# A change to a kernel

A Trainium2 kernel in raw Bass for eight cores. Each change is traced through the code before it is run; then its result is given, and at the end why.

## The inputs

From the reference program:

~~~python
kernel_name = 'mk_seq_postln_d1_jaxref_2048_bb01e1'
def setup_inputs(seed: int = 0):
    np.random.seed(seed)
    _w = jnp.asarray
    def _L0_attn_setup():
        import jax, jax.numpy as jnp
        import numpy as np
        D_MODEL = 2048
        N_HEADS = 16
        HEAD_DIM = D_MODEL // N_HEADS
        WINDOW = 256
        G = 16
        LN_EPS = 1e-05
        def _sparse_mask(T, dtype=jnp.float32):
            i = jnp.arange(T)[:, None]
            j = jnp.arange(T)[None, :]
            band = (j <= i) & (j >= i - WINDOW + 1)
            neg = jnp.array(-jnp.inf, dtype)
            mask = jnp.full((G + T, G + T), neg, dtype)
            mask = mask.at[:G, :].set(0.0)
            mask = mask.at[:, :G].set(0.0)
            mask = mask.at[G:, G:].set(jnp.where(band, jnp.array(0.0, dtype), neg))
            return mask
        key = jax.random.key(seed)
        ks = jax.random.split(key, 6)
        B, T, D = (2, 2048, D_MODEL)
        s = 1.0 / np.sqrt(D)
        return {'x': jax.random.normal(ks[0], (B, T, D), jnp.float32), 'global_tokens': jax.random.normal(ks[1], (1, G, D), jnp.float32) * 0.02, 'ln_scale': jnp.ones((D,), jnp.float32), 'ln_bias': jnp.zeros((D,), jnp.float32), 'Wq': jax.random.normal(ks[2], (D, D), jnp.float32) * s, 'Wk': jax.random.normal(ks[3], (D, D), jnp.float32) * s, 'Wv': jax.random.normal(ks[4], (D, D), jnp.float32) * s, 'Wo': jax.random.normal(ks[5], (D, D), jnp.float32) * s}
    _L0_attn_in = _L0_attn_setup()
    def _L0_ffn_setup():
        import jax, jax.numpy as jnp
        import numpy as np
        DIM = 2048
        HID = 5632
        ZERO_POINT = 128.0
        def _qlinear(x, wq, scale):
            W = (wq.astype(jnp.float32) - ZERO_POINT) * scale[:, None]
            return jnp.einsum('bsd,hd->bsh', x, W)
        key = jax.random.key(seed)
        ks = jax.random.split(key, 7)
        B, S = (4, 2048)
        sg = jax.random.uniform(ks[1], (HID,)) * (0.02 / np.sqrt(DIM)) + 0.0001
        su = jax.random.uniform(ks[3], (HID,)) * (0.02 / np.sqrt(DIM)) + 0.0001
        sd = jax.random.uniform(ks[5], (DIM,)) * (0.02 / np.sqrt(HID)) + 0.0001
        return {'x': jax.random.normal(ks[0], (B, S, DIM), dtype=jnp.float32), 'wq_gate': jax.random.randint(ks[2], (HID, DIM), 0, 256, dtype=jnp.int32), 's_gate': sg, 'wq_up': jax.random.randint(ks[4], (HID, DIM), 0, 256, dtype=jnp.int32), 's_up': su, 'wq_down': jax.random.randint(ks[6], (DIM, HID), 0, 256, dtype=jnp.int32), 's_down': sd}
    _L0_ffn_in = _L0_ffn_setup()
    _d = {
        "L0_attn_x": _L0_attn_in["x"],
        "L0_attn_global_tokens": _L0_attn_in["global_tokens"],
        "L0_attn_ln_scale": _L0_attn_in["ln_scale"],
        "L0_attn_ln_bias": _L0_attn_in["ln_bias"],
        "L0_attn_Wq": _L0_attn_in["Wq"],
        "L0_attn_Wk": _L0_attn_in["Wk"],
        "L0_attn_Wv": _L0_attn_in["Wv"],
        "L0_attn_Wo": _L0_attn_in["Wo"],
        "L0_ffn_wq_gate": _L0_ffn_in["wq_gate"],
        "L0_ffn_s_gate": _L0_ffn_in["s_gate"],
        "L0_ffn_wq_up": _L0_ffn_in["wq_up"],
        "L0_ffn_s_up": _L0_ffn_in["s_up"],
        "L0_ffn_wq_down": _L0_ffn_in["wq_down"],
        "L0_ffn_s_down": _L0_ffn_in["s_down"],
    }
    _x0 = _d["L0_attn_x"]
    _d["L0_attn_x"] = jax.random.normal(jax.random.fold_in(jax.random.key(seed), 1), (8, 2048, 2048), dtype=_x0.dtype)
    del _x0
    return _d
~~~

## The kernel

This version passes the check below. Parts that the changes do not touch are left out, as marked.

~~~python
import numpy as np
import ml_dtypes
import concourse.bass as bass
import concourse.mybir as mybir
from concourse.bass_utils import run_bass_kernel_spmd
F32 = mybir.dt.float32
BF16 = mybir.dt.bfloat16
I32 = mybir.dt.int32
I16 = mybir.dt.int16
AX = mybir.AxisListType
AF = mybir.ActivationFunctionType
ALU = mybir.AluOpType
bfdt = ml_dtypes.bfloat16
D = 2048
T = 2048
NH = 16
HD = 128
G = 16
HID = 5632
NHB = HID // 128
NCK = NHB // 4
WIN = 256
NT = T // 128
NB = T // 512
ND = D // 128
EPS = 1e-5
QSCALE = float(HD) ** -0.5
NEG = -1.0e30
KB = 1024
SW = 400
class Sem:
    def __init__(self, nc, name):
        self.g = nc.semaphore(name)
        self.h = self.g.__enter__()
        self.n = 0
    @property
    def tok(self):
        return (self, self.n)
class Queues:
    def __init__(self, done):
        self.done = done
        self.q = {w: [] for w in ("pe", "dve", "act", "sp", "pool")}
        self.seen = {}
    def _need(self, who, toks):
        need = []
        for tk in toks:
            if tk is not None and tk[1] > self.seen.get((who, tk[0]), 0):
                self.seen[(who, tk[0])] = tk[1]
                need.append(tk)
        return need
    def op(self, who, fn, *toks, inc=True):
        need = self._need(who, toks)
        sem = self.done[who] if inc else None
        if sem is not None:
            sem.n += 1
        self.q[who].append((need, fn, sem, 1))
        return (sem, sem.n) if sem is not None else None
    def dma(self, who, sem, out, in_, *toks):
        need = self._need(who, toks)
        sem.n += 16
        self.q[who].append((need, lambda e: e.dma_start(out=out, in_=in_), sem, 16))
        return (sem, sem.n)
    def wait(self, who, *toks):
        self.q[who].append((self._need(who, toks), None, None, 0))
    def emit(self, blk):
        for who, put in (("pe", blk.tensor), ("dve", blk.vector), ("act", blk.scalar),
                         ("sp", blk.sync), ("pool", blk.gpsimd)):
            def body(e, items=self.q[who]):
                for need, fn, sem, k in items:
                    for s, n in need:
                        e.wait_ge(s.h, n)
                    if fn is not None:
                        ins = fn(e)
                        if sem is not None:
                            ins.then_inc(sem.h, k)
            put(body)
def build_nc():
    nc = bass.Bass("TRN2", target_bir_lowering=False)
    x_in = nc.dram_tensor("x", [T, D], F32, kind="ExternalInput").ap()
    g_in = nc.dram_tensor("g", [128, ND * G], F32, kind="ExternalInput").ap()
    lnw_in = nc.dram_tensor("lnw", [128, ND], F32, kind="ExternalInput").ap()
    lnb_in = nc.dram_tensor("lnb", [128, ND], F32, kind="ExternalInput").ap()
    wq_in = nc.dram_tensor("wq", [NH, 128, D], F32, kind="ExternalInput").ap()
    wk_in = nc.dram_tensor("wk", [NH, 128, D], F32, kind="ExternalInput").ap()
    wv_in = nc.dram_tensor("wv", [NH // 2, 128, ND * 256], F32, kind="ExternalInput").ap()
    wo_in = nc.dram_tensor("wo", [4, 128, ND * 512], F32, kind="ExternalInput").ap()
    wg_in = nc.dram_tensor("wg", [NHB, 128, D], I32, kind="ExternalInput").ap()
    wu_in = nc.dram_tensor("wu", [NHB, 128, D], I32, kind="ExternalInput").ap()
    wd_in = nc.dram_tensor("wd", [4, NCK, 128, 2048], I32, kind="ExternalInput").ap()
    sg_in = nc.dram_tensor("sgv", [128, NHB], F32, kind="ExternalInput").ap()
    su_in = nc.dram_tensor("suv", [128, NHB], F32, kind="ExternalInput").ap()
    sd_in = nc.dram_tensor("sdv", [128, D], F32, kind="ExternalInput").ap()
    id_in = nc.dram_tensor("ident", [128, 128], BF16, kind="ExternalInput").ap()
    mk_in = nc.dram_tensor("mask", [128, 256], F32, kind="ExternalInput").ap()
    ms_in = nc.dram_tensor("msplit", [128, 256], BF16, kind="ExternalInput").ap()
    out_dram = nc.dram_tensor("out", [T, D], F32, kind="ExternalOutput").ap()
    r2_dram = nc.dram_tensor("r2sp", [T, D], F32, kind="Internal").ap()
    ao_dram = nc.dram_tensor("aosp", [NH, 128, T], BF16, kind="Internal").ap()
    v2_dram = nc.dram_tensor("v2sp", [4, 8, 128, 512], F32, kind="Internal").ap()
    def sems(name, n):
        return [Sem(nc, "%s%d" % (name, i)) for i in range(n)]
    s_c = sems("s_c", 5)
    s_g = Sem(nc, "s_g")
    s_sd = Sem(nc, "s_sd")
# ... lines 105 to 115 left out
    s_v2l = sems("s_v2l", 2)
    s_r2l = sems("s_r2l", 2)
    s_r2b = sems("s_r2b", 8)
    s_out = sems("s_out", 2)
    Q = Queues({"pe": Sem(nc, "s_pe"), "dve": Sem(nc, "s_dve"), "act": Sem(nc, "s_act"),
                "sp": None, "pool": Sem(nc, "s_pool")})
    op, dma = Q.op, Q.dma
    from contextlib import ExitStack
    outer = ExitStack()
    def sba(name, cols, dt):
        return outer.enter_context(nc.sbuf_tensor(name, [128, cols], dt))
    ident = sba("identt", 128, BF16)
    lnw = sba("lnwt", ND, F32)
    lnb = sba("lnbt", ND, F32)
    sgt = sba("sgtt", NHB, F32)
    sut = sba("sutt", NHB, F32)
    epsv = sba("epsvt", 1, F32)
    smt = sba("smt", 8 * 32, F32)
    pb = [outer.enter_context(nc.psum_tensor("pb%d" % i, [128, 512], F32)) for i in range(8)]
    base = (nc.sbuf_base + 63) // 64 * 64
    def at(name, cols, dt, off):
        return nc.alloc_sbuf_tensor_at(name, [128, cols], dt, offset=base + off)
    X2, HM, GU, WD, TP, SD = 0, 64 * KB, 152 * KB, 176 * KB, 192 * KB, 196 * KB
    xnfm = at("xnfmt", ND * T, BF16, X2)
    xt = [at("xt%d" % i, D, F32, o) for i, o in enumerate(
        (HM, HM + 8 * KB, HM + 16 * KB, HM + 24 * KB, GU + 8 * KB, HM + 56 * KB))]
    n1 = [at("n1t%d" % i, D, BF16, HM + 32 * KB + 4 * KB * i) for i in range(8)]
# ... lines 143 to 145 left out
    kb = [at("kbt%d" % i, T, BF16, GU + (20 - 16 * i) * KB) for i in range(2)]
    vb = [at("vbt%d" % i, NT * 256, BF16, (WD, GU + 8 * KB)[i]) for i in range(2)]
    A0 = HM + 80 * KB
    sm = [at("smx%d" % i, SW, F32, A0 + 1600 * i) for i in range(3)]
# ... lines 150 to 153 left out
    zg = at("zgt", 256, BF16, A1 + 2048)
    msplit = at("msplitt", 256, BF16, A1 + 2560)
    aostg = [at("aostg%d" % i, 512, BF16, A1 + 3072 + 1024 * i) for i in range(2)]
    vg = [[at("vgt%d" % (4 * i + k), 256, BF16, A1 + 8192 + 512 * (4 * i + k)) for k in range(4)]
          for i in range(2)]
    kg = [at("kgt%d" % i, G, BF16, A1 + 6144 + 64 * i) for i in range(2)]
    rsum = [at("rsumt%d" % i, 4, F32, A1 + 6272 + 32 * i) for i in range(3)]
    mask = at("maskt", 256, F32, A1 + 6400)
    g_fm = at("g_fmt", ND * G, BF16, A1 + 7424)
    xn2 = [at("xn2t%d" % p, ND * 1024, BF16, X2 + 32 * KB * p) for p in range(2)]
    hmid = at("hmidt", NHB * 1024, BF16, HM)
    woT = at("woTt", 4 * ND * 512, BF16, HM)
    aob = [at("aobt%d" % i, NH * 256, BF16, o) for i, o in enumerate(
        (HM + 64 * KB, HM + 72 * KB, X2 + 56 * KB, HM + 80 * KB))]
    gut = [(at("wgt%d" % i, D, BF16, GU + 8 * KB * i),
# ... lines 169 to 177 left out
    r2at = [at("r2at%d" % i, D, F32, X2 + 16 * KB + 8 * KB * i) for i in range(2)]
    v2bt = [at("v2bt%d" % i, D, F32, X2 + 8 * KB * i) for i in range(8)]
    def stat_slot(i):
        o = i * 32
        return dict(st=smt[:, o:o + 24], ag=smt[:, o + 24:o + 26], mean=smt[:, o + 24:o + 25],
                    var=smt[:, o + 25:o + 26], sq=smt[:, o + 26:o + 27],
                    rstd=smt[:, o + 27:o + 28], blk=lambda k: smt[:, o + 6 * k:o + 6 * k + 6])
    def rstd_of(sl, *toks):
        t1 = op("dve", lambda e: e.bn_aggr(sl["ag"], sl["st"]), *toks)
        t2 = op("act", lambda e: e.activation(sl["sq"], sl["var"], AF.Sqrt,
                                              bias=epsv[:, 0:1]), t1)
        return op("dve", lambda e: e.reciprocal(sl["rstd"], sl["sq"]), t2)
    def rstd_exp_ln(sl, *toks):
        t1 = op("dve", lambda e: e.bn_aggr(sl["ag"], sl["st"]), *toks)
        t2 = op("act", lambda e: e.activation(sl["sq"], sl["var"], AF.Ln, bias=epsv[:, 0:1]), t1,
                t_eps)
        return op("act", lambda e: e.activation(sl["rstd"], sl["sq"], AF.Exp, scale=-0.5), t2)
    t_id = dma("act", s_c[0], ident[:, :], id_in[:, :])
    dma("act", s_c[1], lnw[:, :], lnw_in[:, :])
    t_ln = dma("act", s_c[1], lnb[:, :], lnb_in[:, :])
    t_eps = op("dve", lambda e: e.memset(epsv[:, :], EPS))
    op("act", lambda e: e.activation(stat_slot(7)["sq"], epsv[:, 0:1], AF.Ln), t_eps)
    for b in pg + pt + vg[0] + vg[1] + [zg]:
        t_zero = op("dve", lambda e, b=b: e.memset(b[:, :], 0.0))
    t_x1 = {}
    t_n1 = {}
    t_n1free = {}
    t_wqk = {}
    t_wqkfree = {}
    t_wv = {}
    t_wvfree = {}
    def xslot(tt):
        return tt if tt < 6 else (tt - 6) % 4
    def load_x1(tt, *toks):
        t_x1[tt] = dma("sp", s_x[xslot(tt)], xt[xslot(tt)][:, :],
                       x_in[tt * 128:(tt + 1) * 128, :],
                       t_n1[tt - 6 if tt < 10 else tt - 4] if tt >= 6 else None, *toks)
    def wslot(h, q):
        return 2 * (h % 2) + q
    def load_wqk(h, *toks):
        for q, src in ((0, wk_in), (1, wq_in)):
            s = wslot(h, q)
            t_wqk[(h, q)] = dma("pool", s_wqk[s], wqk[s][:, :], src[h],
                                t_wqkfree.get((h - 2, q)), *toks)
    def load_wv(j, *toks):
        t_wv[j] = dma("pool", s_wv, wvt[:, :], wv_in[j], t_wvfree.get(j - 1), *toks)
    for tt in range(4):
        load_x1(tt)
    t_g = dma("pool", s_g, g_fm[:, :], g_in[:, :])
    t_mask = dma("sp", s_c[2], mask[:, :], mk_in[:, :])
    t_msplit = dma("sp", s_c[4], msplit[:, :], ms_in[:, :])
    load_wv(0, t_x1[2])
    load_wqk(0)
    load_x1(4, t_wv[0])
    load_x1(5)
    bfree = {}
    t_rstd1 = {}
    def ln1_stats(tt):
        sl = stat_slot(tt % 4)
        for e4 in range(4):
            t1 = op("dve", lambda e, e4=e4: e.bn_stats(
                sl["blk"](e4), xt[xslot(tt)][:, e4 * 512:(e4 + 1) * 512]), t_x1[tt])
        t_rstd1[tt] = rstd_exp_ln(sl, t1)
    def ln1_norm(tt):
        sl = stat_slot(tt % 4)
        t_n1[tt] = op("dve", lambda e: e.tensor_scalar(
            n1[tt % 8][:, :], xt[xslot(tt)][:, :], sl["mean"], sl["rstd"], ALU.subtract, ALU.mult),
            t_rstd1[tt], t_n1free.get(tt - 8))
        for nx in (tt + 6, tt + 4):
            if nx < NT and (nx < 10) == (nx == tt + 6):
                load_x1(nx)
    t_xn = {}
    trb = {k: pb[k][:, :].bitcast(BF16) for k in (2, 3, 4, 5, 6, 7)}
    def transposed(tiles, banks):
        n = len(tiles)
        per = 4 // n
        w = n * 128
        for g in range(ND // per):
            k, who = banks[g % len(banks)]
            def f(e, g=g, k=k):
                for m in range(per):
                    for i, tt in enumerate(tiles):
                        c = g * per + m
                        o = (m * n + i) * 128
                        ins = e.transpose(trb[k][:, o:o + 128],
                                          n1[tt % 8][:, c * 128:(c + 1) * 128], ident[:, :])
                return ins
            t1 = op("pe", f, t_id, *[t_n1[tt] for tt in tiles], bfree.get(k))
            for tt in tiles:
                t_n1free[tt] = t1
            for m in range(per):
                c = g * per + m
                dst = xnfm[:, c * T + tiles[0] * 128:c * T + tiles[0] * 128 + w]
                src = trb[k][:, m * w:(m + 1) * w]
                if who == "act":
                    t2 = op("act", lambda e, c=c, dst=dst, src=src: e.activation(
                        dst, src, AF.Identity, scale=lnw[:, c:c + 1], bias=lnb[:, c:c + 1]),
                        t1, t_ln)
                else:
                    t2 = op("dve", lambda e, c=c, dst=dst, src=src: e.tensor_scalar(
                        dst, src, lnw[:, c:c + 1], lnb[:, c:c + 1], ALU.mult, ALU.add), t1, t_ln)
            bfree[k] = t2
            for tt in tiles:
                t_xn.setdefault(tt, {})[who] = t2
            yield 4
    t_kq = {}
    t_kg = {}
    t_v = {}
    t_vg = {}
    t_s = {}
    t_pv = {}
    npj = [0]
    def pj_bank():
        npj[0] += 1
        return (0, 1)[npj[0] % 2]
    def proj_kq(h, q, b, pair=None):
        w = wqk[wslot(h, q)]
        bank = pj_bank()
        dst = (kb, qb)[q][h % 2]
        c0, n = (b * 512, 512) if pair is None else (b * 512 + pair * 256, 256)
        toks = [t for i in range(c0 // 128, (c0 + n) // 128) for t in t_xn[i].values()]
        for dc in range(ND):
            t1 = op("pe", lambda e, dc=dc: e.matmul(
                pb[bank][:, 0:n], w[:, dc * 128:(dc + 1) * 128],
                xnfm[:, dc * T + c0:dc * T + c0 + n],
                start=(dc == 0), stop=(dc == ND - 1)),
                t_wqk[(h, q)], *toks, bfree.get(bank), inc=(dc == ND - 1))
            if dc < ND - 1:
                yield n // 256
        t_wqkfree[(h, q)] = t1
        bfree[bank] = t_kq[(h, q, b)] = op("act", lambda e: e.activation(
            dst[:, c0:c0 + n], pb[bank][:, 0:n], AF.Copy,
            scale=QSCALE if q else 1.0), t1, t_s.get((h - 2, NT - 1)))
        yield n // 256
    def spare_bank():
        n = nstep[0] - 2
        return pj_bank() if n < 16 else 7 - 2 * (n // 4 % 2)
    def proj_kg(h):
        w = wqk[wslot(h, 0)]
        bank = spare_bank()
        def f(e):
            for dc in range(ND):
                ins = e.matmul(pb[bank][:, 0:G], w[:, dc * 128:(dc + 1) * 128],
                               g_fm[:, dc * G:(dc + 1) * G], start=(dc == 0), stop=(dc == ND - 1))
            return ins
        t1 = op("pe", f, t_wqk[(h, 0)], t_g, bfree.get(bank))
        bfree[bank] = t_kg[h] = op("act", lambda e: e.copy(kg[h % 2][:, :], pb[bank][:, 0:G]),
                                   t1, t_s.get((h - 2, NT - 1)))
        yield 2
    def proj_v(j, tt, who):
        bank = pj_bank()
        dst = vb[j % 2]
        for dc in range(ND):
            t1 = op("pe", lambda e, dc=dc: e.matmul(
                pb[bank][:, 0:256], xnfm[:, dc * T + tt * 128:dc * T + (tt + 1) * 128],
                wvt[:, dc * 256:(dc + 1) * 256], start=(dc == 0), stop=(dc == ND - 1)),
                t_wv[j], *t_xn[tt].values(), bfree.get(bank), inc=(dc == ND - 1))
            if dc < ND - 1:
                yield 1
        t_wvfree[j] = t1
        out = dst[:, tt * 256:(tt + 1) * 256]
        if who == "act":
            t2 = op("act", lambda e: e.copy(out, pb[bank][:, 0:256]), t1, t_n1[4] if j == 1 else None,
                    t_pv.get((2 * j - 3, NT - 1)))
        else:
            t2 = op("dve", lambda e: e.tensor_copy(out, pb[bank][:, 0:256]), t1,
                    t_n1[4] if j == 1 else None,
                    t_pv.get((2 * j - 3, NT - 1)))
        bfree[bank] = t_v[(j, tt)] = t2
        yield 1
    t_vgz = {}
    def proj_vg(j):
        bank = spare_bank()
        def f(e):
            for i in range(2):
                for dc in range(ND):
                    ins = e.matmul(pb[bank][:, i * G:(i + 1) * G],
                                   wvt[:, dc * 256 + i * 128:dc * 256 + (i + 1) * 128],
                                   g_fm[:, dc * G:(dc + 1) * G], start=(dc == 0), stop=(dc == ND - 1))
            return ins
        t1 = op("pe", f, t_wv[j], t_g, bfree.get(bank))
        t_wvfree[j] = t1
        z = zg[:, :].rearrange("p (i u k) -> p i u k", i=2, u=4)
        for u in range(4):
            t2 = op("act", lambda e, u=u: e.copy(
                z[:, :, u, 0:G], pb[bank][:, 0:2 * G].rearrange("p (i k) -> p i k", i=2)),
                t1, t_zero, t_vg.get(j - 1))
        bfree[bank] = t_vgz[j] = t2
        yield 4
    def turn_vg(j):
        n = nstep[0] - 2
        bank = 7 if n < 16 else 7 - 2 * (n // 4 % 2)
        dst = pb[bank][:, :].bitcast(BF16)
        def f(e):
            for i in range(2):
                ins = e.transpose(dst[:, i * 128:(i + 1) * 128], zg[:, i * 128:(i + 1) * 128],
                                  ident[:, :])
            return ins
        t1 = op("pe", f, t_vgz[j], bfree.get(bank))
        for u in range(4):
            t2 = op("act", lambda e, u=u: e.copy(
                vg[j % 2][u][32 * u:32 * u + G, :], dst[32 * u:32 * u + G, 0:256]),
                t1, t_zero, t_pv.get((2 * j - 3, NT - 1)))
        bfree[bank] = t_vg[j] = t2
        yield 1
    t_exp = {}
    t_p = {}
# ... lines 385 to 388 left out
    def lo_of(t):
        return 256 if t == 0 else 128
    def u_scores(u):
        h, t = units[u]
        lo, par, bank = lo_of(t), h % 2, 2 + u % 2
        s0 = max(2 - t, 0) * 128
        def f(e):
            e.matmul(pb[bank][:, s0:384], qb[par][:, t * 128:(t + 1) * 128],
                     kb[par][:, (t - 2) * 128 + s0:(t + 1) * 128], start=True, stop=True)
            return e.matmul(pb[bank][:, 384:SW], qb[par][:, t * 128:(t + 1) * 128], kg[par][:, :],
                            start=True, stop=True)
        t1 = op("pe", f, t_kq[(h, 0, t // 4)], t_kq[(h, 1, t // 4)], t_kg[h], bfree.get(bank))
# ... lines 401 to 403 left out
        if t >= 2:
            t2 = op("dve", lambda e: e.copy_predicated(
                own, mask[:, 0:128].bitcast(I32), pb[bank][:, 0:128]), t1, t_mask)
        else:
            t2 = op("dve", lambda e: e.tensor_tensor(own, own, mask[:, 128:256], ALU.add),
                    t1, t_mask)
        t3 = op("dve", lambda e: e.tensor_reduce(r[:, 0:1], pb[bank][:, lo:SW], AX.X, ALU.max,
                                                 negate=True), t2, t_exp.get(u - 3))
        bfree[bank] = t_exp[u] = op("act", lambda e: e.activation(
            s[:, lo:SW], pb[bank][:, lo:SW], AF.Exp, bias=r[:, 0:1], scale=1.0,
            accum_out=r[:, 1:2]), t3, t_p.get(u - 3))
    def u_norm(u):
        h, t = units[u]
        lo = lo_of(t)
        s, r = sm[u % 3], rsum[u % 3]
        t1 = op("dve", lambda e: e.reciprocal(r[:, 2:3], r[:, 1:2]), t_exp[u])
        op("dve", lambda e: e.tensor_scalar(
            pn[u % 3][:, lo - 128:256], s[:, lo:384], r[:, 2:3], None, ALU.mult),
            t1, t_t.get(u - 3))
        t_p[u] = op("dve", lambda e: e.tensor_scalar(
            pg[u // 4 % 2][:, 32 * (u % 4):32 * (u % 4) + G], s[:, 384:SW], r[:, 2:3], None,
            ALU.mult), t_zero, t_t.get(u // 4 * 4 - 5))
    def u_trans(u):
# ... lines 427 to 430 left out
        def f(e):
            ins = e.transpose(trb[k][:, 0:128], pn[u % 3][:, 128:256], ident[:, :])
            if t > 0:
                ins = e.transpose(trb[k][:, 128:256], pn[u % 3][:, 0:128], ident[:, :])
            if end == 384:
                ins = e.transpose(trb[k][:, 256:384], pg[u // 4 % 2][:, :], ident[:, :])
            return ins
        free = t_pv.get(units[u - 3]) if u >= 3 else None
        t_t[u] = op("pe", f, t_p[u], bfree.get(k))
        t1 = op("dve", lambda e: e.copy_predicated(
            p[:, 0:256].rearrange("p (a k) -> p a k", a=2),
            msplit[:, :].rearrange("p (a k) -> p a k", a=2).bitcast(I16),
            trb[k][:, 0:128].unsqueeze(1).broadcast_to([128, 2, 128])), t_t[u], free, t_msplit, t_zero)
        if t > 0:
            t1 = op("act", lambda e: e.copy(p[:, 256:end + 128], trb[k][:, 128:end]), t1, free)
        bfree[k] = t_pt[u] = t1
    def u_pv(u):
# ... lines 448 to 451 left out
        def f(e):
            ps = pb[k][:, (t % 4) * 128:(t % 4 + 1) * 128]
            for kt, c in ((t - 2, 0), (t - 1, 2), (t, 1)):
                if kt >= 0:
                    ins = e.matmul(ps, vb[j % 2][:, kt * 256 + o:kt * 256 + o + 128],
                                   p[:, c * 128:(c + 1) * 128],
                                   start=(t % 4 == 0 and kt == max(t - 2, 0)), stop=False)
            if t % 4 == 3:
                for i in range(4):
                    ins = e.matmul(pb[k][:, i * 128:(i + 1) * 128], vg[j % 2][i][:, o:o + 128],
                                   p[:, 384:512], start=False, stop=(i == 3))
            return ins
        t_pv[(h, t)] = op("pe", f, t_pt[u], t_v[(j, t)], t_vg[j], bfree.get(k))
        if t % 4 == 3:
            b = (h * 4 + t // 4)
            bfree[k] = op("dve", lambda e: e.tensor_copy(aostg[b % 2][:, :], pb[k][:, :]),
                          t_pv[(h, t)], t_ao.get(b - 2))
            t_ao[b] = dma("sp", s_ao[b % 2], ao_dram[h][:, (t // 4) * 512:(t // 4 + 1) * 512],
                          aostg[b % 2][:, :], bfree[k])
    def draw(stream, weight):
        while weight > 0:
            w = next(stream, None)
            if w is None:
                return
            weight -= w
    def step(unit, stream, weight):
        u = None
        if unit is not None:
            units.append(unit)
            u = len(units) - 1
            u_scores(u)
            nstep[0] = u
        else:
            nstep[0] += 1
        n = nstep[0]
        if 0 <= n - 1 < len(units):
            u_norm(n - 1)
        draw(stream, weight / 3)
        if 0 <= n - 2 < len(units):
            u_trans(n - 2)
        draw(stream, weight / 3)
        if 0 <= n - 3 < len(units):
            u_pv(n - 3)
        draw(stream, weight / 3)
    nstep = [0]
    def chain(*gens):
        for g in gens:
            for w in g:
                yield w
    def weave(main, side, every):
        have = 0
        for w in main:
            have += w
            yield w
            if have >= every:
                have -= every
                x = next(side, None)
                if x is not None:
                    yield x
        for x in side:
            yield x
    def kq(h, b):
        return chain(proj_kq(h, 0, b), proj_kq(h, 1, b))
    def vt(j, tiles, who):
        return chain(*[proj_v(j, tt, who) for tt in tiles])
    BIG = 1 << 30
    AA = ((6, "act"), (7, "act"))
    AD = ((6, "act"), (7, "dve"))
    def run(*gens):
        draw(chain(*gens), BIG)
    def ln1_next():
        tt = lnq[0]
        lnq[0] += 1
        if tt + 1 < NT:
            ln1_stats(tt + 1)
        ln1_norm(tt)
    def S(tt):
        if tt < NT:
            ln1_stats(tt)
        return
        yield
    def N(tt):
        if tt < NT:
            ln1_norm(tt)
        return
        yield
    def SN(*tiles):
        return chain(*[g for tt in tiles for g in (S(tt + 1), N(tt))])
    def tr(*tiles, banks=AA):
        return transposed(list(tiles), banks)
    def V(*tiles):
        return vt(0, tiles, "act")
    def P(h, q, b):
        return proj_kq(h, q, b)
    AAAD = ((6, "act"), (7, "act"), (6, "act"), (7, "dve"))
    run(S(0), N(0))
    for tt in range(4):
        st = tr(tt, banks=AAAD)
        draw(st, 8)
        if tt < 3:
            run(S(tt + 1), st, N(tt + 1))
        else:
            run(st)
    load_wqk(1, t_x1[7])
    run(V(0, 1, 2, 3), proj_vg(0), S(4), proj_kg(0), turn_vg(0), N(4), P(0, 0, 0), S(5), N(5))
    run(weave(P(0, 1, 0), tr(4, 5), 4), S(6), V(4, 5), N(6), S(7))
    st = chain(N(7), weave(chain(proj_kg(1), P(1, 0, 0)), tr(6, 7), 4))
    for t in range(4):
        step((0, t), iter(()), 6)
    run(st, S(8), V(6, 7), N(8), P(0, 0, 1), S(9), N(9), S(10))
    run(weave(chain(P(0, 1, 1), SN(10), P(1, 1, 0)), tr(8, 9), 8))
    run(weave(chain(SN(11), P(1, 0, 1), P(1, 1, 1)), tr(10, 11), 8))
    run(V(8, 9, 10, 11), SN(12), P(0, 0, 2), SN(13))
    run(weave(chain(P(0, 1, 2), SN(14), P(1, 0, 2)), tr(12, 13), 8))
    run(SN(15))
    st = weave(chain(P(1, 1, 2), V(12, 13)), tr(14, 15), 8)
    for t in range(4, 8):
        step((0, t), st, 20)
    run(st)
    st = chain(V(14, 15), kq(0, 3), kq(1, 3))
    draw(st, 20)
    for t in range(8, 12):
        step((0, t), st, 20)
    draw(st, 20)
    for t in range(12, 16):
        step((0, t), st, 20)
    draw(st, BIG)
    t_xt_done = t_n1[NT - 1]
    t_n1_done = t_n1free[NT - 1]
    t_wo = [None] * 4
    def load_wo(i):
        sl, ch = i // 4, i % 4
        c0 = ch * ND * 128
        t_wo[sl] = dma("pool", s_wos[sl],
                       woT[:, sl * ND * 512 + c0:sl * ND * 512 + c0 + ND * 128],
                       wo_in[sl][:, c0:c0 + ND * 128], t_xt_done, t_n1_done)
    load_wqk(2)
    load_wv(1)
    load_wqk(3)
    AOB = (0, 1, 2, 3, 0, 1, 3, 0)
    t_aob = {}
# ... lines 593 to 595 left out
    def load_aob(b):
        t_aob[b] = dma("sp", s_aob[AOB[b]],
                       aob[AOB[b]][:, :].rearrange("p (h k) -> p h k", h=NH),
                       ao_dram[:, :, b * 256:(b + 1) * 256].rearrange("h p k -> p h k"),
                       *[t_aofree[i] for i in range(b) if AOB[i] == AOB[b]], t_ao[4 * (NH - 1) + b // 2],
                       (t_proj_done if b else t_wqkfree[(NH - 2, 1)]),
                       *(t_attn if AOB[b] == 3 else ()))
    def load_x(tt):
        t_x[tt] = dma("sp", s_xr[tt % 2], v1t[tt % 2][:, :],
                      x_in[tt * 128:(tt + 1) * 128, :], t_r2.get(tt - 2),
                      t_wvfree[NH // 2 - 1], t_pv[(NH - 3, NT - 1)])
    order = iter([(h, t) for h in range(NH) for t in range(NT)][16:])
    for h in range(2, NH):
        j = h // 2
        for b in range(NB):
            v = []
            if h == 2:
                v = [vt(1, range(4 * b, 4 * b + 4), "dve")]
            elif h % 2 == 0:
                v = [vt(j, range(8 + 2 * b, 10 + 2 * b), "dve")]
            elif j + 1 < NH // 2:
                v = [vt(j + 1, range(2 * b, 2 * b + 2), "dve")]
            head = [proj_kg(h)] if b == 0 else []
            if b == 0:
                gens = head + [kq(h, b)] + v
            else:
                gens = head + v + [kq(h, b)]
            if h == 2 and b == 0:
                gens = gens[:-1] + [proj_vg(1)] + gens[-1:] + [turn_vg(1)]
            if h % 2 == 1 and j + 1 < NH // 2 and b == NB - 1:
                gens = [proj_vg(j + 1)] + gens[:-1] + [turn_vg(j + 1)] + gens[-1:]
            weight = 64 + (64 if h == 2 else 32 if v else 0)
            st = chain(*gens)
            i = (h - 2) * NB + b
            n = 5 if i % 4 == 1 and i < 48 else 4
            draw(st, 12)
            for _ in range(n):
                step(next(order), st, (weight - 12) / n)
            if h == NH - 1 and b == 2:
                load_aob(0)
                load_x(0)
                load_x(1)
            draw(st, BIG)
            if i % 3 == 2 and i // 3 < 16:
                load_wo(i // 3)
        if h % 2 == 0 and j + 1 < NH // 2:
            load_wv(j + 1)
        if h + 2 < NH:
            load_wqk(h + 2)
    t_proj_done = (Q.done["pe"], Q.done["pe"].n)
    t_sd = [None]
# ... lines 647 to 651 left out
    nsil = [0]
    def load_gu(p, hb, *toks):
        s = hb % 3
        dma("pool", s_gu[s], gut[s][0][:, :], wg_in[hb], t_attn[0], *toks)
        t_gul[(p, hb)] = dma("pool", s_gu[s], gut[s][1][:, :], wu_in[hb])
    def center(tile, *toks):
        return op("dve", lambda e: e.tensor_scalar(tile[:, :], tile[:, :], -128.0, None,
                                                   ALU.add), *toks)
    def center_gu(p, hb):
        center(gut[hb % 3][0], t_gul[(p, hb)])
        t_guw[(p, hb)] = center(gut[hb % 3][1])
# ... lines 663 to 668 left out
        bank = 6 + b % 2
        def f(e):
            for k in range(4):
                c = 4 * b + k
                ins = e.transpose(trv[bank - 6][:, k * 128:(k + 1) * 128],
                                  n2t[tt % 2][:, c * 128:(c + 1) * 128], ident[:, :])
            return ins
        t1 = op("pe", f, t_n2[tt], bfree.get(bank))
        t_n2free[tt] = t1
        dst = xn2[p][:, :].rearrange("p (c k) -> p c k", c=ND)
        bfree[bank] = t_xn2[tt] = op("act", lambda e: e.copy(
            dst[:, 4 * b:4 * b + 4, tl * 128:(tl + 1) * 128],
            trv[bank - 6][:, 0:512].rearrange("p (c k) -> p c k", c=4)), t1)
    def wo_tile(tt):
        b, half = tt // 2, tt % 2
        sl = stat_slot(tt % 2)
        v1 = v1t[tt % 2]
        for e4 in range(4):
# ... lines 687 to 719 left out
    st = wo_tile(0)
# ... lines 721 to 728 left out
    for tt in range(1, NT):
        draw(wo_tile(tt), BIG)
        if tt in (4, 7, 10):
# ... lines 732 to 745 left out
                def f(e, gu=gu, bank=bank, tc=tc):
                    for dc in range(ND):
                        ins = e.matmul(pb[bank][:, :], w[gu][:, dc * 128:(dc + 1) * 128],
                                       xn2[p][:, dc * 1024 + tc * 512:dc * 1024 + tc * 512 + 512],
                                       start=(dc == 0), stop=(dc == ND - 1))
                    return ins
# ... lines 752 to 770 left out
    def gate_up(p, hook):
        for hb in range(NHB):
            hook(hb)
            gate_up_block(p, hb)
# ... lines 775 to 777 left out
    def nwd(p):
        return 4 if p == 0 else 10
    def load_wd(p, k, *toks):
        b = k % nwd(p)
        t_wdl[(p, k)] = dma("pool", s_wd[b], wdt[b][:, :], wd_in[k // NCK, k % NCK], *toks)
    def center_wd(p, k):
        t_wdw[(p, k)] = center(wdt[k % nwd(p)], t_wdl[(p, k)])
    def down_mm(p, k, ti, first, last, *toks):
        def f(e):
            for j in range(4):
                hb = (k % NCK) * 4 + j
                ins = e.matmul(pb[ti][:, :],
                               hmid[:, hb * 1024 + ti * 128:hb * 1024 + (ti + 1) * 128],
                               wdt[k % nwd(p)][:, j * 512:(j + 1) * 512],
                               start=(first and j == 0), stop=(last and j == 3))
            return ins
        return op("pe", f, t_wdw[(p, k)], *toks)
    def after_chunk(p, k, t1, tail_hook):
        t_dn[(p, k)] = t1
        n = nwd(p)
        if k + n < 4 * NCK:
            load_wd(p, k + n, t1)
        tail_hook(k)
        if k + 2 < 4 * NCK:
            center_wd(p, k + 2)
# ... lines 803 to 821 left out
    def ln3_load(ti):
        s = ti % 2
        last = [t_v2s[(e, j)] for e in range(3, 4) for j in range(8)] if ti < 2 else []
        a = dma("sp", s_v2l[s], v2at[s][:, :].rearrange("p (e k) -> p e k", e=4),
                v2_dram[:, ti].rearrange("e p k -> p e k"),
                t_v2s[(0, ti)], t_v2s[(1, ti)], t_v2s[(2, ti)], t_v2s[(3, ti)],
                t_lnst.get(ti - 2), *last)
        b = dma("sp", s_r2l[s], r2at[s][:, :], r2_dram[ti * 128:(ti + 1) * 128, :],
                t_r2[ti], t_lnst.get(ti - 2))
        t_lnld[ti] = (a, b)
    def ln3_tile(ti):
        s = ti % 2
        sl = stat_slot(s)
        v = v2at[s]
        t1 = op("dve", lambda e: e.tensor_tensor(v[:, :], v[:, :], r2at[s][:, :], ALU.add),
                *t_lnld[ti])
        for e4 in range(4):
# ... lines 839 to 844 left out
    def down_b():
# ... lines 846 to 851 left out
        t_add = {}
        def evac(e4, ti, t1):
            s = ti % 2
            vs = v2bt[ti][:, e4 * 512:(e4 + 1) * 512]
            bfree[ti] = op("dve", lambda e: e.tensor_tensor(
                silt[s][:, :], pb[ti][:, :], sd_bc[:, e4 * 512:(e4 + 1) * 512], ALU.mult),
                t1, sil_free.get(s))
            who = "pool" if e4 < 3 else "dve"
            t_add[ti] = sil_free[s] = op(who, lambda e: e.tensor_tensor(vs, vs, silt[s][:, :], ALU.add),
                                         bfree[ti], t_res[ti])
        def stats(e4, ti):
            sl = stat_slot(ti)
            t_st[ti] = op("dve", lambda e: e.bn_stats(
                sl["blk"](e4), v2bt[ti][:, e4 * 512:(e4 + 1) * 512]), t_add[ti])
# ... lines 866 to 906 left out
    def hook_a(hb):
        if hb == 1:
            for b in range(4):
                transpose_quarter(NT - 1, b)
            t_sd[0] = dma("sp", s_sd, sd_bc[:, :], sd_in[:, :], t_n2free[NT - 1], t_n2free[NT - 2])
        if NHB - 8 <= hb < NHB - 4:
            load_wd(0, hb - NHB + 8, t_r2[NT - 1], t_r2[NT - 2])
        if hb == NHB - 1:
            center_wd(0, 0)
            center_wd(0, 1)
    gate_up(0, hook_a)
    def hook_d(k):
        if k in (4 * NCK - 16, 4 * NCK - 12, 4 * NCK - 8):
            load_gu(1, (k - 4 * NCK + 16) // 4, t_gu[(0, NHB - 1)])
        if k == 4 * NCK - 3:
            center_gu(1, 0)
            center_gu(1, 1)
# ... lines 924 to 926 left out
    def hook_b(hb):
        if hb >= 3 and hb % 5 == 3 and hb // 5 < 8:
            ti = hb // 5
            ln3_tile(ti)
            if ti + 2 < 8:
                ln3_load(ti + 2)
        if NHB - 8 <= hb < NHB - 4:
            load_wd(1, hb - NHB + 8, t_dn[(0, 4 * NCK - 1)])
        if hb == NHB - 1:
            center_wd(1, 0)
            center_wd(1, 1)
# ... lines 938 to 940 left out
    down_b()
    Q.wait("sp", *[s.tok for s in s_out])
    with nc.Block() as blk:
        Q.emit(blk)
    outer.close()
    return nc
def host_prepare(L0_attn_x, L0_attn_global_tokens, L0_attn_ln_scale, L0_attn_ln_bias,
                 L0_attn_Wq, L0_attn_Wk, L0_attn_Wv, L0_attn_Wo,
                 L0_ffn_wq_gate, L0_ffn_s_gate, L0_ffn_wq_up, L0_ffn_s_up,
                 L0_ffn_wq_down, L0_ffn_s_down):
    ac = np.ascontiguousarray
    x = np.asarray(L0_attn_x, dtype=np.float32)
    g = ac(np.asarray(L0_attn_global_tokens, np.float32).reshape(G, ND, 128)
           .transpose(2, 1, 0).reshape(128, ND * G))
    lnw = ac(np.asarray(L0_attn_ln_scale, np.float32).reshape(ND, 128).T)
    lnb = ac(np.asarray(L0_attn_ln_bias, np.float32).reshape(ND, 128).T)
    def warr(w, nslice, csz):
        return ac(np.asarray(w, np.float32).T.reshape(ND, 128, nslice, csz)
                  .transpose(2, 1, 0, 3).reshape(nslice, 128, ND * csz))
    def warr_i(w, nslice, csz):
        return ac(np.asarray(w, np.int32).T.reshape(ND, 128, nslice, csz)
                  .transpose(2, 1, 0, 3).reshape(nslice, 128, ND * csz).astype(np.int32))
    wq = warr(L0_attn_Wq, NH, HD)
    wk = warr(L0_attn_Wk, NH, HD)
    wv = warr(L0_attn_Wv, NH // 2, 256)
    wo = warr(L0_attn_Wo, 4, 512)
    wg = warr_i(L0_ffn_wq_gate, NHB, 128)
    wu = warr_i(L0_ffn_wq_up, NHB, 128)
    wd = ac(np.asarray(L0_ffn_wq_down, np.int32).T.reshape(NCK, 4, 128, 4, 512)
            .transpose(3, 0, 2, 1, 4).reshape(4, NCK, 128, 2048))
    sg = ac(np.asarray(L0_ffn_s_gate, np.float32).reshape(NHB, 128).T)
    su = ac(np.asarray(L0_ffn_s_up, np.float32).reshape(NHB, 128).T)
    sd = ac(np.broadcast_to(np.asarray(L0_ffn_s_down, np.float32).reshape(1, D), (128, D)))
    ident = np.eye(128, dtype=bfdt)
    row = np.arange(128)[:, None]
    col = np.arange(128)[None, :]
    mask = np.concatenate([np.where(col > row, 1.0, 0.0), np.where(col <= row, 0.0, NEG)],
                          axis=1).astype(np.float32)
    msplit = np.concatenate([np.where(col < row, 1.0, 0.0), np.where(col >= row, 1.0, 0.0)],
                            axis=1).astype(bfdt)
    shared = dict(g=g, lnw=lnw, lnb=lnb, wq=wq, wk=wk, wv=wv, wo=wo,
                  wg=wg, wu=wu, wd=wd, sgv=sg, suv=su, sdv=sd,
                  ident=ident, mask=mask, msplit=msplit)
    in_maps = []
    for core in range(8):
        m = dict(shared)
        m["x"] = ac(x[core])
        in_maps.append(m)
    return in_maps
_NC_CACHE = {}
def kernel(**inputs):
    in_maps = host_prepare(**inputs)
    if "nc" not in _NC_CACHE:
        _NC_CACHE["nc"] = build_nc()
    nc = _NC_CACHE["nc"]
    res = run_bass_kernel_spmd(nc, in_maps, core_ids=list(range(8)))
    out = np.stack([np.asarray(res.results[i]["out"]) for i in range(8)], axis=0)
    return out.astype(np.float32)
~~~

## The check

Each version is built for the chip and then run in the instruction-level simulator with its race detector on. The run must end, and the outputs must be finite and agree with the reference within bounds. A version can fail by a data race, a semaphore race, a deadlock, NaN or inf, wrong values, a read of memory that it has not written, or a refusal by the build. The simulator fills memory that was never written with NaN and refuses most reads of bytes that still belong to an earlier tile.

## Change 1, to the kernel above

~~~diff
--- before.py
+++ after.py
@@ -78,8 +78,7 @@
     nc = bass.Bass("TRN2", target_bir_lowering=False)
     x_in = nc.dram_tensor("x", [T, D], F32, kind="ExternalInput").ap()
     g_in = nc.dram_tensor("g", [128, ND * G], F32, kind="ExternalInput").ap()
-    lnw_in = nc.dram_tensor("lnw", [128, ND], F32, kind="ExternalInput").ap()
-    lnb_in = nc.dram_tensor("lnb", [128, ND], F32, kind="ExternalInput").ap()
+    lnp_in = nc.dram_tensor("lnp", [128, 2 * ND], F32, kind="ExternalInput").ap()
     wq_in = nc.dram_tensor("wq", [NH, 128, D], F32, kind="ExternalInput").ap()
     wk_in = nc.dram_tensor("wk", [NH, 128, D], F32, kind="ExternalInput").ap()
     wv_in = nc.dram_tensor("wv", [NH // 2, 128, ND * 256], F32, kind="ExternalInput").ap()
@@ -125,8 +124,8 @@
     def sba(name, cols, dt):
         return outer.enter_context(nc.sbuf_tensor(name, [128, cols], dt))
     ident = sba("identt", 128, BF16)
-    lnw = sba("lnwt", ND, F32)
-    lnb = sba("lnbt", ND, F32)
+    lnp = sba("lnpt", 2 * ND, F32)
+    lnw, lnb = lnp[:, 0:ND], lnp[:, ND:2 * ND]
     sgt = sba("sgtt", NHB, F32)
     sut = sba("sutt", NHB, F32)
     epsv = sba("epsvt", 1, F32)
@@ -187,14 +186,8 @@
         t2 = op("act", lambda e: e.activation(sl["sq"], sl["var"], AF.Sqrt,
                                               bias=epsv[:, 0:1]), t1)
         return op("dve", lambda e: e.reciprocal(sl["rstd"], sl["sq"]), t2)
-    def rstd_exp_ln(sl, *toks):
-        t1 = op("dve", lambda e: e.bn_aggr(sl["ag"], sl["st"]), *toks)
-        t2 = op("act", lambda e: e.activation(sl["sq"], sl["var"], AF.Ln, bias=epsv[:, 0:1]), t1,
-                t_eps)
-        return op("act", lambda e: e.activation(sl["rstd"], sl["sq"], AF.Exp, scale=-0.5), t2)
     t_id = dma("act", s_c[0], ident[:, :], id_in[:, :])
-    dma("act", s_c[1], lnw[:, :], lnw_in[:, :])
-    t_ln = dma("act", s_c[1], lnb[:, :], lnb_in[:, :])
+    t_ln = dma("act", s_c[1], lnp[:, :], lnp_in[:, :])
     t_eps = op("dve", lambda e: e.memset(epsv[:, :], EPS))
     op("act", lambda e: e.activation(stat_slot(7)["sq"], epsv[:, 0:1], AF.Ln), t_eps)
     for b in pg + pt + vg[0] + vg[1] + [zg]:
@@ -223,21 +216,29 @@
         t_wv[j] = dma("pool", s_wv, wvt[:, :], wv_in[j], t_wvfree.get(j - 1), *toks)
     for tt in range(4):
         load_x1(tt)
+    load_wv(0, t_x1[2])
     t_g = dma("pool", s_g, g_fm[:, :], g_in[:, :])
-    t_mask = dma("sp", s_c[2], mask[:, :], mk_in[:, :])
-    t_msplit = dma("sp", s_c[4], msplit[:, :], ms_in[:, :])
-    load_wv(0, t_x1[2])
     load_wqk(0)
     load_x1(4, t_wv[0])
     load_x1(5)
+    t_mask = dma("sp", s_c[2], mask[:, :], mk_in[:, :])
+    t_msplit = dma("sp", s_c[4], msplit[:, :], ms_in[:, :])
     bfree = {}
+    t_ag1 = {}
     t_rstd1 = {}
     def ln1_stats(tt):
         sl = stat_slot(tt % 4)
         for e4 in range(4):
             t1 = op("dve", lambda e, e4=e4: e.bn_stats(
                 sl["blk"](e4), xt[xslot(tt)][:, e4 * 512:(e4 + 1) * 512]), t_x1[tt])
-        t_rstd1[tt] = rstd_exp_ln(sl, t1)
+            if e4 == 3:
+                t_ag1[tt] = op("dve", lambda e: e.bn_aggr(sl["ag"], sl["st"]), t1)
+            yield 0
+    def ln1_rstd(tt):
+        sl = stat_slot(tt % 4)
+        op("act", lambda e: e.activation(sl["sq"], sl["var"], AF.Ln, bias=epsv[:, 0:1]),
+           t_ag1[tt], t_eps)
+        t_rstd1[tt] = op("act", lambda e: e.activation(sl["rstd"], sl["sq"], AF.Exp, scale=-0.5))
     def ln1_norm(tt):
         sl = stat_slot(tt % 4)
         t_n1[tt] = op("dve", lambda e: e.tensor_scalar(
@@ -248,7 +249,7 @@
                 load_x1(nx)
     t_xn = {}
     trb = {k: pb[k][:, :].bitcast(BF16) for k in (2, 3, 4, 5, 6, 7)}
-    def transposed(tiles, banks):
+    def transposed(tiles, banks, mid=None):
         n = len(tiles)
         per = 4 // n
         w = n * 128
@@ -276,9 +277,11 @@
                 else:
                     t2 = op("dve", lambda e, c=c, dst=dst, src=src: e.tensor_scalar(
                         dst, src, lnw[:, c:c + 1], lnb[:, c:c + 1], ALU.mult, ALU.add), t1, t_ln)
+                for tt in tiles:
+                    t_xn.setdefault(tt, {})[c] = t2
+                if mid is not None and c == mid[0]:
+                    mid[1]()
             bfree[k] = t2
-            for tt in tiles:
-                t_xn.setdefault(tt, {})[who] = t2
             yield 4
     t_kq = {}
     t_kg = {}
@@ -295,13 +298,13 @@
         bank = pj_bank()
         dst = (kb, qb)[q][h % 2]
         c0, n = (b * 512, 512) if pair is None else (b * 512 + pair * 256, 256)
-        toks = [t for i in range(c0 // 128, (c0 + n) // 128) for t in t_xn[i].values()]
+        tiles = range(c0 // 128, (c0 + n) // 128)
         for dc in range(ND):
             t1 = op("pe", lambda e, dc=dc: e.matmul(
                 pb[bank][:, 0:n], w[:, dc * 128:(dc + 1) * 128],
                 xnfm[:, dc * T + c0:dc * T + c0 + n],
                 start=(dc == 0), stop=(dc == ND - 1)),
-                t_wqk[(h, q)], *toks, bfree.get(bank), inc=(dc == ND - 1))
+                t_wqk[(h, q)], *[t_xn[i][dc] for i in tiles], bfree.get(bank), inc=(dc == ND - 1))
             if dc < ND - 1:
                 yield n // 256
         t_wqkfree[(h, q)] = t1
@@ -331,7 +334,7 @@
             t1 = op("pe", lambda e, dc=dc: e.matmul(
                 pb[bank][:, 0:256], xnfm[:, dc * T + tt * 128:dc * T + (tt + 1) * 128],
                 wvt[:, dc * 256:(dc + 1) * 256], start=(dc == 0), stop=(dc == ND - 1)),
-                t_wv[j], *t_xn[tt].values(), bfree.get(bank), inc=(dc == ND - 1))
+                t_wv[j], t_xn[tt][dc], bfree.get(bank), inc=(dc == ND - 1))
             if dc < ND - 1:
                 yield 1
         t_wvfree[j] = t1
@@ -498,7 +501,7 @@
         for g in gens:
             for w in g:
                 yield w
-    def weave(main, side, every):
+    def pace(main, side, every):
         have = 0
         for w in main:
             have += w
@@ -508,8 +511,8 @@
                 x = next(side, None)
                 if x is not None:
                     yield x
-        for x in side:
-            yield x
+    def weave(main, side, every):
+        return chain(pace(main, side, every), side)
     def kq(h, b):
         return chain(proj_kq(h, 0, b), proj_kq(h, 1, b))
     def vt(j, tiles, who):
@@ -526,55 +529,59 @@
             ln1_stats(tt + 1)
         ln1_norm(tt)
     def S(tt):
-        if tt < NT:
-            ln1_stats(tt)
+        return ln1_stats(tt) if tt < NT else iter(())
+    def A(tt):
+        ln1_rstd(tt)
         return
         yield
     def N(tt):
-        if tt < NT:
-            ln1_norm(tt)
+        ln1_norm(tt)
         return
         yield
-    def SN(*tiles):
-        return chain(*[g for tt in tiles for g in (S(tt + 1), N(tt))])
+    def ANS(tt):
+        return chain(A(tt), N(tt), S(tt + 1))
+    def rolling(first):
+        for tt in range(first, NT):
+            for k, w in enumerate(S(tt)):
+                if k < 2:
+                    run((A, N)[k](tt - 1))
+                yield w
+        run(A(NT - 1), N(NT - 1))
+    SIX = list(zip((2, 3, 4, 5, 6, 7, 2, 3), ("act", "act", "dve", "act", "act", "dve", "act", "act")))
     def tr(*tiles, banks=AA):
         return transposed(list(tiles), banks)
-    def V(*tiles):
-        return vt(0, tiles, "act")
+    def V(*tiles, by="act"):
+        return vt(0, tiles, by)
     def P(h, q, b):
         return proj_kq(h, q, b)
-    AAAD = ((6, "act"), (7, "act"), (6, "act"), (7, "dve"))
-    run(S(0), N(0))
-    for tt in range(4):
-        st = tr(tt, banks=AAAD)
-        draw(st, 8)
-        if tt < 3:
-            run(S(tt + 1), st, N(tt + 1))
-        else:
-            run(st)
-    load_wqk(1, t_x1[7])
-    run(V(0, 1, 2, 3), proj_vg(0), S(4), proj_kg(0), turn_vg(0), N(4), P(0, 0, 0), S(5), N(5))
-    run(weave(P(0, 1, 0), tr(4, 5), 4), S(6), V(4, 5), N(6), S(7))
-    st = chain(N(7), weave(chain(proj_kg(1), P(1, 0, 0)), tr(6, 7), 4))
+    def tr0(tt):
+        b = [2 + (4 * tt + i) % 6 for i in range(4)]
+        return transposed([tt], list(zip(b, ("act", "act", "dve", "act"))),
+                          (5, lambda: ln1_rstd(tt + 1)) if tt < 3 else None)
+    run(S(0), A(0), N(0), S(1))
+    run(tr0(0), N(1), S(2))
+    run(tr0(1), N(2), S(3))
+    run(tr0(2), N(3), V(0, 1))
+    run(tr0(3), V(2, by="dve"), proj_vg(0), S(4), V(3), ANS(4))
+    load_wqk(1, t_x1[6])
+    run(P(0, 0, 0), proj_kg(0), turn_vg(0), A(5), N(5), P(0, 1, 0))
+    run(weave(tr(4, 5, banks=SIX), S(6), 8))
+    run(A(6), N(6), pace(V(4, 5), S(7), 6), A(7), N(7))
+    ln = chain(S(8), rolling(9))
+    run(pace(chain(proj_kg(1), P(1, 0, 0)), ln, 6))
+    run(weave(pace(P(1, 1, 0), ln, 8), tr(6, 7, banks=SIX), 4))
+    run(pace(P(0, 0, 1), ln, 8))
+    run(weave(pace(chain(P(0, 1, 1), V(6, 7), P(1, 0, 1), P(1, 1, 1)), ln, 8),
+              chain(tr(8, 9, banks=SIX), tr(10, 11, banks=SIX)), 8))
+    st = weave(pace(chain(V(8, 9), P(0, 0, 2), P(0, 1, 2), V(10, 11), P(1, 0, 2), P(1, 1, 2)), ln, 8),
+               chain(tr(12, 13), tr(14, 15)), 12)
     for t in range(4):
-        step((0, t), iter(()), 6)
-    run(st, S(8), V(6, 7), N(8), P(0, 0, 1), S(9), N(9), S(10))
-    run(weave(chain(P(0, 1, 1), SN(10), P(1, 1, 0)), tr(8, 9), 8))
-    run(weave(chain(SN(11), P(1, 0, 1), P(1, 1, 1)), tr(10, 11), 8))
-    run(V(8, 9, 10, 11), SN(12), P(0, 0, 2), SN(13))
-    run(weave(chain(P(0, 1, 2), SN(14), P(1, 0, 2)), tr(12, 13), 8))
-    run(SN(15))
-    st = weave(chain(P(1, 1, 2), V(12, 13)), tr(14, 15), 8)
-    for t in range(4, 8):
-        step((0, t), st, 20)
-    run(st)
-    st = chain(V(14, 15), kq(0, 3), kq(1, 3))
-    draw(st, 20)
-    for t in range(8, 12):
-        step((0, t), st, 20)
-    draw(st, 20)
-    for t in range(12, 16):
-        step((0, t), st, 20)
+        step((0, t), st, 50)
+    run(st, ln)
+    st = chain(V(12, 13), P(0, 0, 3), V(14, 15), P(0, 1, 3), kq(1, 3))
+    draw(st, 12)
+    for t in range(4, 16):
+        step((0, t), st, 15)
     draw(st, BIG)
     t_xt_done = t_n1[NT - 1]
     t_n1_done = t_n1free[NT - 1]
@@ -978,7 +985,7 @@
                           axis=1).astype(np.float32)
     msplit = np.concatenate([np.where(col < row, 1.0, 0.0), np.where(col >= row, 1.0, 0.0)],
                             axis=1).astype(bfdt)
-    shared = dict(g=g, lnw=lnw, lnb=lnb, wq=wq, wk=wk, wv=wv, wo=wo,
+    shared = dict(g=g, lnp=ac(np.concatenate([lnw, lnb], axis=1)), wq=wq, wk=wk, wv=wv, wo=wo,
                   wg=wg, wu=wu, wd=wd, sgv=sg, suv=su, sdv=sd,
                   ident=ident, mask=mask, msplit=msplit)
     in_maps = []
~~~

### Trace

1. Hunks in order.
   - `lnw_in`/`lnb_in` become `lnp_in` [128, 32].
   - SBUF `lnw`/`lnb` become views of `lnp`.
   - `rstd_exp_ln` is removed. One DMA on `s_c[1]` replaces two.
   - The loads of `g_fm`, `mask`, `msplit` and `wvt` are reordered on the pool and sp queues.
   - `ln1_stats` becomes a generator ending in `bn_aggr` (`t_ag1`). New `ln1_rstd` issues Ln, then Exp, on act.
   - `transposed` gains `mid`, and `t_xn` is keyed by chunk `c`. `proj_kq` and `proj_v` wait per chunk.
   - `weave` is split into `pace` plus a tail. New helpers `A`, `ANS` and `rolling` schedule the LN1 pieces, and `SIX` and `tr0` let transposes use banks 2 to 7.
   - The head 0/1 schedule is rewritten, and `load_wqk(1)` waits `t_x1[6]`.
   - The host passes `lnp`.

2. `lnp`. The host concatenates two [128, 16] arrays into [128, 32] F32. The DMA fills all 32 columns and `t_ln` is (s_c[1], 16). `lnw[:, c:c+1]` slices an access pattern again, as `dst[:, ...]` in `turn_vg` does. Readers pass `t_ln`. The bytes total 128 per partition before and after. Closed.

3. Load order. Pool runs wv(0), which waits `t_x1[2]`, then g, then wqk(0). Sp has issued x tiles 0 to 3 by then, next tile 4 waiting `t_wv[0]`, tile 5, mask and msplit. Every token belongs to an instruction emitted earlier, so no cycle arises. `u_scores` passes `t_mask` and `u_trans` passes `t_msplit`. The address lines of `wqk` are left out; slots 2 and 3 get their first load under the earlier x token, and whether those bytes overlap `xt` cannot be formed from the printed lines.

4. `ln1_stats`. Four `bn_stats` run on dve, then `bn_aggr` waits `t1`, the fourth, whose dve count covers the other three. `t_ag1[tt]` is set in the body of the fourth trip, before its yield. Slots are `tt % 4`. For tile 4 reusing slot 0, `bn_aggr` of tile 4 waits a dve count later than `N(0)`, so the mean is not overwritten early. Holds.

5. `ln1_rstd`. The first instruction is `activation(sl["sq"], sl["var"], AF.Ln, ...)` with `t_ag1[tt], t_eps`; its returned token is dropped. The second is `activation(sl["rstd"], sl["sq"], AF.Exp, scale=-0.5)` with no token at all. Question: what orders the write of `sl["sq"]` (smt column `o + 26`) before the Exp reads it? `Queues.op` emits `wait_ge` only for tokens given, so the Exp has an empty `need` list. The two are neighbours on act, with nothing between them.

6. Does act queue order close it? The removed code passed `t2`, the Ln's own token, to the Exp, so act waited on `s_act` before reading. The Trainium skill's VectorE page measures that a same-engine read after write without a semaphore returns stale data. It names a ScalarE accumulator output used as the next op's `scale` operand as one such case, and states that AWS's compiler treats a same-engine read-after-write as needing a semaphore. Strict FIFO there is issue order, not visibility of the write; the ScalarE page also says back-to-back ACTIVATEs overlap by about 93 ns. Each operand here is one column, so the read falls within the pipeline of the write. Could another wait stand in? `_need` adds waits only from the Exp's own token list, and any act wait on the Ln would have to come before the Exp in the queue; nothing does. The pair stays unordered, on the first call `A(0)` and on all sixteen tiles.

7. The other users of these columns. `ln1_norm` waits `t_rstd1[tt]`, the Exp's act count, which covers the Exp. The Ln of tile tt+4 writes the same `sq`; its `t_ag1` lies after `N(tt)` on dve, which waited for the Exp. Only the Ln-to-Exp link is open.

8. `t_xn` per chunk. `t_xn[tt][c]` is the token of the op that wrote columns of chunk c. Matmul dc of `proj_kq` reads exactly chunk dc of its tiles and waits those tokens; `proj_v` likewise. `bfree[k]` is the last `t2` of one engine, covering the group's other copies. Closed by `t_xn.setdefault(tt, {})[c] = t2`.

9. Emission order. A missing key would stop the build.
   - `tr0(0)` calls `ln1_rstd(1)` at c = 5, after `S(1)`; `tr0(1)` and `tr0(2)` are alike. `P(0,0,0)` follows `tr0(3)`.
   - The `ln` stream gives S(8) in ticks 1 to 4, tile 9 in 5 to 8, tile 10 in 9 to 12; N(8) falls at tick 6, N(9) at 10, N(11) at 18, N(13) at 26, N(15) at 33.
   - `proj_kg(1), P(1,0,0)` has weight 34, so 5 ticks; P(1,1,0) adds 4 and P(0,0,1) adds 4, giving 13. `tr(8,9)` starts after N(9).
   - The next weave has weight 128 and 16 ticks. `tr(10,11)` starts at weight 72 with 21 ticks, past 18.
   - The last weave begins at 29; `tr(14,15)` starts at weight 108, and tick 33 comes at weight 32. All keys exist.

10. `n1` reuse. N(12) needs `t_n1free[4]`, set by `tr(4,5)`; N(14) at tick 30 needs `tr(6,7)`, finished in the P(1,1,0) weave. `n1[6]` and `n1[7]` overlap `xt[5]` (HM + 56 KiB); N(6) waits an act token that follows `t_ag1[6]`, a dve count after N(5). Closed.

11. Later steps. `st` has weight 192. Before `step((0, 12))` at least 12 + 8·15 = 132 is drawn, and P(0,1,3) ends at 128, so its key exists. The bank lines of `u_trans` and `u_pv` are left out; interleaving them with transposes on 6 and 7 cannot be settled from the printed lines.

12. Weighing. The schedule, keys and buffer reuse hold where the lines are printed. The Ln-to-Exp link in step 5 is unordered on every schedule, at the very first tile, before any other doubtful place. The forecast is a data race on `sl["sq"]`; stale values or NaN would only be consequences.

Verdict before the run: it fails with a data race (chance of passing: 9 in 100).

### Result

The version failed with a data race.

~~~text
RaceCondition: Single-core race (core 0)
READ(smt) without proper synchronization with prior op WRITE(smt) which is Activation instruction #4, but this READ is only synchronized with Activation instructions through #0.
Prior Instruction I-23427 : ACT Activation out=[dt.float32@smt_set+26:[[256, 128], [1, 1]]] in=[dt.float32@smt_set+25:[[256, 128], [1, 1]], dt.float32@epsvt_set:[[1, 128], [1, 1]], 1, 0] func=ActivationFunctionType.Ln  update:S[s_act]++1
Current Instruction I-23428 : ACT Activation out=[dt.float32@smt_set+27:[[256, 128], [1, 1]]] in=[dt.float32@smt_set+26:[[256, 128], [1, 1]], 0, -0.5, 0] func=ActivationFunctionType.Exp  update:S[s_act]++1
~~~

## Trying a fix

Step 5 found this fault. The message's WRITE is the Ln, Activation instruction #4, into `smt` column 26, which is `sl["sq"]`; its READ is the Exp into column 27, `sl["rstd"]`. The Exp's token list is empty, so ACT is synchronized only through #0. The repair can pass the Ln's token.

~~~diff
--- before.py
+++ after.py
@@ -237,7 +237,8 @@
     def ln1_rstd(tt):
         sl = stat_slot(tt % 4)
-        op("act", lambda e: e.activation(sl["sq"], sl["var"], AF.Ln, bias=epsv[:, 0:1]),
-           t_ag1[tt], t_eps)
-        t_rstd1[tt] = op("act", lambda e: e.activation(sl["rstd"], sl["sq"], AF.Exp, scale=-0.5))
+        t1 = op("act", lambda e: e.activation(sl["sq"], sl["var"], AF.Ln, bias=epsv[:, 0:1]),
+                t_ag1[tt], t_eps)
+        t_rstd1[tt] = op("act", lambda e: e.activation(sl["rstd"], sl["sq"], AF.Exp, scale=-0.5),
+                         t1)
     def ln1_norm(tt):
         sl = stat_slot(tt % 4)
~~~

The Exp now waits on `s_act` for the count that the Ln adds, so its read of `sl["sq"]` follows the write at all sixteen tiles. The wait names an instruction already ahead of it on act, so no cycle arises, and no count or space changes. The remaining risk is a second fault that the first one hid: the rewritten schedule interleaves transposes on banks 6 and 7 with attention steps whose bank lines are left out, and the address lines of `wqk` are left out too. Chance of passing: 72 in 100.

The patched version passed the check.

The run confirms that the Exp's wait on the Ln closes the reported race and that no second fault shows in this check; the patched version was not run on a chip. The patch cures the fault: the program now waits for the producer. It gives up only an overlap of the Ln with the Exp, and every part of the change stays. No other printed pair needs the same mending.

## Why change 1 failed

The deciding rule comes from the Trainium skill's VectorE page: queue order on one engine does not make a read after write safe. Before the change, `rstd_exp_ln` passed `t2` to the Exp, so act waited for the Ln's completion. A chip would likely be harmed, since that page measures stale same-engine reads on trn2; this exact Ln-to-Exp pair was not run on a chip.

The trace in hindsight. Steps 5 and 6 decided the case and hold: neither act's queue nor another wait orders the pair. The recount agrees with steps 9 and 11: `P(1,0,0)` with `proj_kg(1)` weighs 34 and gives 5 ticks, `tr(10,11)` starts at weight 72 with 13 + 8 = 21 ticks, and 12 + 8·15 = 132 exceeds 128.

Step 3 (the `wqk` addresses) and step 11 (the banks of `u_trans` and `u_pv`) rested on left-out lines and were left open. The patched version keeps both arrangements and passed, so neither trips this check; that settles nothing about the chip.

To carry over. When a helper that chains two dependent instructions is split or inlined, check that the second still waits for the first's completion, by its own token, by a wait that already covers it or by an explicit drain, since adjacency on the queue of ScalarE or VectorE does not cover a read after write.
